# A change to a kernel

A Trainium2 kernel in raw Bass. Each change is traced through the code before it is run; then its result is given, and at the end why.

## The inputs

The reference program's inputs, by name, type and shape:

~~~text
L0_attn_x: float32 [8, 512, 128]
L0_attn_Wq: float32 [128, 128]
L0_attn_Wk: float32 [128, 128]
L0_attn_Wv: float32 [128, 128]
L0_ffn_gate_w: float32 [32, 128]
L0_ffn_e_bias: float32 [32]
L0_ffn_up_w: float32 [32, 64, 128]
L0_ffn_down_w: float32 [32, 128, 64]
L0_ffn_shared_up_w: float32 [256, 128]
L0_ffn_shared_down_w: float32 [128, 256]
~~~

## The kernel

This version passes the check below. Parts that the changes do not touch are left out, as marked.

~~~python
from contextlib import ExitStack
import concourse.bass as bass
import numpy as np
from concourse import mybir
F32 = mybir.dt.float32
F32R = mybir.dt.float32r
BF16 = mybir.dt.bfloat16
ALU = mybir.AluOpType
ACT = mybir.ActivationFunctionType
AXX, AXXYZ = mybir.AxisListType.X, mybir.AxisListType.XYZ
P = 128
B, T, D = 8, 512, 128
TT = T // P
NT = B * TT
H, HD = 16, 8
QUAD = 4
NQ = H // QUAD
NE, EI = 32, 64
SI = 256
NG, GE = 8, 4
TOPG, TOPK = 4, 6
ROUTED_SCALE = 2.5
SLICES = NE * EI // P
EPS = P // EI
NSH = SI // P
# ... lines 26 to 32 left out
COPIES = 4
ROWS = COPIES * HD
MAX_PARTS = 3
TILES = TT * QUAD
# ... lines 37 to 39 left out
STORES = 8
LOADS = 2
MAXES = MAX_PARTS
# ... lines 43 to 49 stand in the diff
SC_AT = {}
DOWN_AT = {u: [] for u in range(UNITS)}
def place_scores():
    at = TILES + FIRST_AHEAD
# ... lines 54 to 61 stand in the diff
            at += n
            left -= n
    assert at == TILES * STEPS
# ... lines 65 to 75 left out
def build(nc, x, wqT, wkT, wvT, gateT, e_bias, upT, down, shared_upT, shared_down, rope, ident_d,
          expert_rows, head_rows, out):
    ctx = ExitStack()
    with ctx:
        def sb(name, shape, dt=F32):
            return ctx.enter_context(nc.sbuf_tensor(name, shape, dt))
        def sem(name):
            return ctx.enter_context(nc.semaphore(name))
# ... lines 84 to 86 left out
        xnT = sb("xnT", [P, B * T])
        wq = sb("wq", [P, D]); wk = sb("wk", [P, D]); wv = sb("wv", [P, D])
        gate = sb("gate", [P, NE]); ebias = sb("ebias", [P, NE])
# ... lines 90 to 103 stand in the diff
        v_aug = sb("v_aug", [P, 2, TT, H, VW])
        probs = sb("probs", [P, 2, QUAD, T])
        relu = sb("relu", [P, RELUS, T])
        gated = sb("gated", [P, 2, T])
        g = sb("g", [P, 2, T])
        sh = sb("sh", [P, NSH, T])
# ... lines 110 to 120 left out
        sig = sb("sig", [P, NT, NE])
# ... lines 122 to 125 left out
        msk = sb("msk", [P, TT, NE + 2]); etop = sb("etop", [P, TT, 8]); emark = sb("emark", [P, TT, NE + 2])
        wsum = sb("wsum", [P, 2, TT]); junk = sb("junk", [P, 1])
        bank = [ctx.enter_context(nc.psum_tensor(n, [P, 512], F32))
# ... lines 129 to 147 stand in the diff
        n_step = sem("n_step"); n_cut = sem("n_cut"); m_turned = sem("m_turned"); m_ready = sem("m_ready")
        t_done = sem("t_done"); probs_ready = sem("probs_ready")
        pv_done = sem("pv_done"); att_ready = sem("att_ready"); att_turned = sem("att_turned")
        rec_ready = sem("rec_ready"); atty_ready = sem("atty_ready")
        v_done = sem("v_done"); v_ready = sem("v_ready")
        gate_turned = sem("gate_turned")
        up_done = sem("up_done"); relu_ready = sem("relu_ready")
        gated_ready = sem("gated_ready"); g_ready = sem("g_ready")
        sh_done = sem("sh_done"); sh_relu = sem("sh_relu"); sh_ready = sem("sh_ready")
        down_done = sem("down_done"); shdown_done = sem("shdown_done")
# ... lines 158 to 176 stand in the diff
        def rows_of(h):
            return slice(h * ROWS, (h + 1) * ROWS)
        def max_rows_of(h):
# ... lines 180 to 183 left out
        def x_of(i):
            return x_first[:, i * TT:(i + 1) * TT, :] if i < FIRST_X else x_next[:]
        def proj_b(i, w):
            return st_b[w] if i == 0 else (pv_b, acc_b)[w] if i == 1 else up_b
        def wait(eng, semaphore, count):
            if count > 0:
                eng.wait_ge(semaphore, count)
        def cut_max(own, eng, s):
            own.wait_ge(s_read, (s + 1) * TILES)
            wait(own, m_turned, s)
            src = nmax[:, s % 2, :]
            eng.tensor_copy(n_parts[:, 0, :], src).then_inc(n_step, 1)
            own.wait_ge(n_step, s * MAX_PARTS + 1)
            eng.tensor_tensor(n_rest[:], src, n_parts[:, 0, :], ALU.subtract).then_inc(n_step, 1)
            own.wait_ge(n_step, s * MAX_PARTS + 2)
            eng.tensor_copy(n_parts[:, 1, :], n_rest[:]).then_inc(n_step, 1)
            own.wait_ge(n_step, s * MAX_PARTS + 3)
            eng.tensor_tensor(n_parts[:, 2, :], n_rest[:], n_parts[:, 1, :], ALU.subtract).then_inc(n_cut, 1)
        block = ctx.enter_context(nc.Block())
        @block.sync
        def _(sp):
            def load_x(i):
                if i > FIRST_X:
                    sp.wait_ge(xn_ready, i - 1)
                sp.dma_start(x_of(i), x[i * T:(i + 1) * T, :].rearrange("(t p) d -> p t d", p=P)).then_inc(x_ld[i], 16)
            def store_rows(b, w, heads, done):
                dram, copies = ((q_dram, Q_COPIES), (k_dram, K_COPIES))[w]
                t_at = slice(b * T, (b + 1) * T)
                for part, ready in ((0, hi_ready), (1, lo_ready)):
                    sp.wait_ge(ready, b * 2 + w + 1)
                    for c in copies[part]:
                        sp.dma_start(dram[heads, c, :, t_at],
                                     qk_parts[heads.start * HD:heads.stop * HD, w, part, :].bitcast(F32)).then_inc(done, 16)
            def store_parts(b):
                for w in range(2):
                    store_rows(b, w, slice(0, H), stored)
            def load_stack(b, j):
# ... lines 221 to 228 stand in the diff
                    sp.dma_start(stacks[:, j, w, :].bitcast(F32),
                                 dram[j * QUAD:(j + 1) * QUAD, :, :, t_at].rearrange("h c d t -> (h c d) t")
                                 ).then_inc(st_ld[j], 16)
            def load_max(s):
                sp.wait_ge(m_ready, s + 1)
                wait(sp, t_done, (s - 1) * TILES)
                for k in range(MAX_PARTS):
                    sp.dma_start(m_rows[k::ROWS, s % 2, :].rearrange("h (q t) -> h q t", t=P),
                                 m_parts[k * TILES:(k + 1) * TILES, :]).then_inc(m_ld[s % NQ], 16)
            def store_gates(b):
                sp.wait_ge(gT_ready, b + 1)
                sp.dma_start(gate_dram[b * NE:(b + 1) * NE, :], gT[:]).then_inc(gate_stored, 16)
            def load_gates(group):
                b, j = group // NQ, group % NQ
# ... lines 243 to 249 stand in the diff
                    sp.dma_start(gate_at[e * EI:(e + 1) * EI, group % RING, :, :],
                                 gate_dram[b * NE:(b + 1) * NE, :].rearrange("(j n e) t -> j e n t", n=GATES, e=EPS)[j, e]
                                 .partition_broadcast(EI)).then_inc(gate_ld[group % RING], 16)
            def load_residual(b):
                wait(sp, sum_ready, b)
                sp.dma_start(x_res[:], x[b * T:(b + 1) * T, :].rearrange("(t p) d -> p t d", p=P)
                             ).then_inc(x_res_ld, 16)
            def store_y(b):
                sp.wait_ge(y_ready, b + 1)
                sp.dma_start(out[b * T:(b + 1) * T, :].rearrange("(t p) d -> p t d", p=P),
# ... lines 260 to 284 stand in the diff
            for s in range(STEPS):
                b, j = s // NQ, s % NQ
                if s + 1 < STEPS:
# ... lines 288 to 302 left out
                if b + 1 < B:
                    sp.wait_ge(t_done, (s + 1) * TILES)
                    load_stack(b + 1, j)
            store_y(B - 1)
            sp.wait_ge(y_stored, B * 16)
        @block.gpsimd
        def _(pool):
            def set_v(i):
# ... lines 311 to 320 stand in the diff
                v, inv, p0, t0 = (ln[:, k, at] for k in range(4))
                step = [first]
                def then(ins):
                    step[0] += 1
                    ins.then_inc(ln_step, 1)
                    pool.wait_ge(ln_step, step[0])
                pool.wait_ge(var_ready, batches[-1] + 1)
                then(nc.gpsimd.tensor_scalar(v, mv[:, at, 1], 1.0, EPS_LN, ALU.mult, ALU.add))
                then(nc.gpsimd.tensor_tensor(p0, v, half[:, 0:n], ALU.pow))
                then(nc.gpsimd.tensor_tensor(t0, p0, p0, ALU.mult))
                then(nc.gpsimd.tensor_tensor(inv, t0, v, ALU.mult))
                then(nc.gpsimd.tensor_scalar(t0, inv, -0.5, 1.5, ALU.mult, ALU.add))
                then(nc.gpsimd.tensor_tensor(inv, p0, t0, ALU.mult))
            def normalise(i, tiles):
                if i < FIRST_X:
                    pool.wait_ge(x_ld[i], 16)
                if tiles[0] == 0:
                    wait(pool, xnT_psum, i - 1)
                for k in tiles:
                    t = i * TT + k
                    last = nc.gpsimd.tensor_scalar(xn[:, i % 2, k, :], x_of(i)[:, k, :], mv[:, t, 0:1], ln[:, 1, t:t + 1],
                                                   ALU.subtract, ALU.mult)
                    if k == TT - 1:
# ... lines 344 to 354 stand in the diff
                    nc.gpsimd.tensor_copy(qk_parts[:, w, 0, :], src).then_inc(hi_ready, 1)
                else:
                    pool.wait_ge(hi_ready, b * 2 + w + 1)
                    nc.gpsimd.tensor_tensor(qk_parts[:, w, 1, :], src, qk_parts[:, w, 0, :].bitcast(F32),
                                            ALU.subtract).then_inc(lo_ready, 1)
# ... lines 360 to 373 left out
            def finish(b):
                pool.wait_ge(sum_ready, b + 1)
                pool.wait_ge(atty_ready, (b + 1) * NQ)
                wait(pool, y_stored, b * 16)
                nc.gpsimd.tensor_tensor(y[:, 1, :], y[:, 0, :], att_y[:].rearrange("p t j c -> p (t j c)"),
                                        ALU.add).then_inc(y_ready, 1)
# ... lines 380 to 400 stand in the diff
                if kt == CUT_KT - 1 and NQ < q + 1 < STEPS:
                    cut_max(pool, nc.gpsimd, q + 1)
# ... lines 403 to 405 left out
                    split(b + 2, SPLIT_UNIT.index(n))
                if n in SQUARE_UNIT and b + 1 < B:
# ... lines 408 to 414 stand in the diff
            finish(B - 1)
# ... lines 416 to 432 stand in the diff
                if b < 2:
                    act.wait_ge(v_set, 2 * b + 2)
                wait(act, pv_done, (b - 1) * SLICES)
                nc.scalar.activation(v_aug[:, b % 2, :, :, 0:HD],
                                     up_b[:].rearrange("p (t h d) -> p t h d", t=TT, h=H), ACT.Copy).then_inc(v_ready, 1)
# ... lines 438 to 444 stand in the diff
                    act.wait_ge(m_ld[(s - 1) % NQ], ((s - 1) // NQ + 1) * (MAXES * 16))
                nc.scalar.activation(m_parts[:], up_b[0:MAX_PARTS * TILES, 0:P], ACT.Copy).then_inc(m_ready, 1)
            def gate_out(b):
                act.wait_ge(gate_turned, b + 1)
                wait(act, gate_stored, b * 16)
                nc.scalar.activation(gT[:, :], up_b[0:NE, :], ACT.Copy).then_inc(gT_ready, 1)
# ... lines 451 to 455 left out
            def relu_out(u):
                act.wait_ge(up_done, u + 1)
                wait(act, g_ready, u - RELUS + 1)
                nc.scalar.activation(relu[:, u % RELUS, :], up_b[:], ACT.Relu).then_inc(relu_ready, 1)
            def att_evac(q):
                act.wait_ge(pv_done, (q + 1) * TT)
                wait(act, att_turned, q)
# ... lines 463 to 484 stand in the diff
                    relu_out(u - 1)
                exponent(u, 0)
# ... lines 487 to 495 left out
                if b + 1 < B:
                    if n == V_UNIT and b:
                        v_out(b + 1)
                    if n in SH_UNIT:
                        shared_relu(b + 1, SH_UNIT.index(n))
# ... lines 501 to 509 stand in the diff
                    if n == LOGIT_UNIT:
                        logits_out(b + 2)
# ... lines 512 to 516 left out
        def _(dve):
            done = [0]
            def then(ins):
                done[0] += 1
                ins.then_inc(link, 1)
                dve.wait_ge(link, done[0])
            def stats_of(i):
                dve.wait_ge(x_ld[i], 16)
                at = i * TT if i < FIRST_X else 0
                for t in range(TT):
                    last = nc.vector.bn_stats(stats[:, at + t, :], x_of(i)[:, t, :])
                then(last)
            def moments(i):
                at = i * TT if i < FIRST_X else 0
                for t in range(TT):
                    last = nc.vector.bn_aggr(mv[:, i * TT + t, :], stats[:, at + t, :])
                return last
            def invert_first():
# ... lines 535 to 538 left out
                then(nc.vector.tensor_tensor(l4[2], l4[3], l4[1], ALU.add))
                then(nc.vector.tensor_scalar(l4[3], l4[2], 0.5, None, ALU.mult))
# ... lines 541 to 571 stand in the diff
                if piece == 0:
# ... lines 573 to 579 stand in the diff
                    nc.vector.tensor_tensor(pr(1), e4[:, :, :, 0], e4[:, :, :, 1], ALU.min)
                    nc.vector.tensor_tensor(pr(2), e4[:, :, :, 2], e4[:, :, :, 3], ALU.max)
# ... lines 582 to 588 left out
                elif piece == 2:
                    for t in range(TT):
                        last = nc.vector.max(out=gtop[:, t, :], in_=gsc[:, t, 0:NG])
                    then(last)
                    then(nc.vector.memset(gtop[:, :, TOPG:], LOW))
                elif piece == 3:
                    for t in range(TT):
                        last = nc.vector.match_replace(out=gmark[:, t, :], in_to_replace=gtop[:, t, :],
# ... lines 597 to 603 left out
                elif piece == 5:
                    for t in range(TT):
                        last = nc.vector.max(out=etop[:, t, :], in_=msk[:, t, 0:NE])
                    then(last)
                    then(nc.vector.memset(etop[:, :, TOPK:], LOW))
                elif piece == 6:
                    for t in range(TT):
                        last = nc.vector.match_replace(out=emark[:, t, :], in_to_replace=etop[:, t, :],
# ... lines 612 to 618 left out
                elif piece == 8:
                    then(nc.vector.reciprocal(wsum[:, 0, :], wsum[:, 1, :]))
                    then(nc.vector.tensor_scalar(wsum[:, 1, :], wsum[:, 0, :], ROUTED_SCALE, None, ALU.mult))
                    wait(dve, gate_turned, b)
# ... lines 623 to 629 stand in the diff
                if i == 0:
                    wait(dve, n_cut, s - 1)
                at = max_column(i)
                nc.vector.tensor_reduce(out=nmax[:, s % 2, at:at + 1], in_=sc_b[tile % SC_BANKS][:],
                                        op=ALU.max, axis=AXX, negate=True).then_inc(s_read, 1)
            def att_out(q):
# ... lines 636 to 642 left out
                nc.vector.tensor_tensor(att_y[:, :, j, :].rearrange("p t (h d) -> p t h d", d=HD),
                                        a4[:, :, 0:HD].rearrange("p (t h) d -> p t h d", h=QUAD),
                                        rec[:].rearrange("p (t h) -> p t h", h=QUAD).unsqueeze(3)
                                        .to_broadcast([P, TT, QUAD, HD]), ALU.mult).then_inc(atty_ready, 1)
            def add_residual(b):
                dve.wait_ge(x_res_ld, (b + 1) * 16)
                dve.wait_ge(down_done, (b + 1) * SLICES)
# ... lines 650 to 677 stand in the diff
                if n == SUM_UNIT and b:
                    add_residual(b - 1)
# ... lines 680 to 687 left out
                if b + FIRST_X < B:
                    if n == STATS_UNIT:
                        stats_of(b + FIRST_X)
                    if n == AGGR_UNIT:
# ... lines 692 to 698 stand in the diff
                if n in end and b + 1 < B:
                    route(b + 1, end[n])
            att_out(STEPS - 1)
            add_residual(B - 1)
# ... lines 703 to 726 stand in the diff
                    m = nc.tensor.matmul(up_b[:, t * NE:(t + 1) * NE], xnT[:, i * T + t * P:i * T + (t + 1) * P], gate[:],
                                         start=True, stop=True)
# ... lines 729 to 734 left out
            def shared_up(b, i):
                nc.tensor.matmul(up_b[:], sup[:, i * P:(i + 1) * P], xnT[:, b * T:(b + 1) * T],
                                 start=True, stop=True).then_inc(sh_done, 1)
# ... lines 738 to 742 left out
            def max_transpose(s):
# ... lines 744 to 746 left out
                nc.tensor.matmul(up_b[0:MAX_PARTS * TILES, 0:P], n_parts[:].rearrange("p k c -> p (k c)"),
                                 ident_b[:], start=True, stop=True).then_inc(m_turned, 1)
            def att_transpose(q):
                pe.wait_ge(att_ready, q + 1)
                for t in range(TT):
                    m = nc.tensor.transpose(up_b[:, t * P:(t + 1) * P], att_sb[:, t * P:(t + 1) * P], ident[:])
                m.then_inc(att_turned, 1)
# ... lines 754 to 764 stand in the diff
            def weights_max(u, h):
                j, kt = u // TT % NQ, u % TT
                if kt == 0 and h == 0:
# ... lines 768 to 775 stand in the diff
            def weights_product(u, h):
                j, kt = u // TT % NQ, u % TT
                nc.tensor.matmul(st_b[h % 2][:], stacks[rows_of(h), j, 1, kt * P:(kt + 1) * P],
                                 stacks[rows_of(h), j, 0, :], start=False, stop=True).then_inc(t_done, 1)
# ... lines 780 to 786 left out
            def pv(u):
                b, j, kt = u // SLICES, u // TT % NQ, u % TT
# ... lines 789 to 810 left out
            def shared_down(b, i):
                pe.wait_ge(sh_ready, b * NSH + i + 1)
                down_slice(sh[:, i, :], sdn[:, i, :], False, False).then_inc(shdown_done, 1)
            def expert_up(u):
                b, n, kt, q = u // SLICES, u % SLICES, u % TT, u // TT
# ... lines 816 to 824 left out
                if b + 1 < B:
                    if n == V_UNIT and b:
                        pe.wait_ge(v_ready, b + 2)
                    if n in SH_UNIT:
                        pe.wait_ge(sh_relu, (b + 1) * NSH + SH_UNIT.index(n) + 1)
# ... lines 830 to 888 stand in the diff
                if u:
                    pv(u - 1)
                wait(pe, relu_ready, u)
# ... lines 892 to 899 left out
                if b + 1 < B:
                    if n == V_UNIT and b:
                        make_v(b + 1)
                    if n in SH_UNIT:
                        shared_up(b + 1, SH_UNIT.index(n))
# ... lines 905 to 913 stand in the diff
                    if n == LOGIT_UNIT:
# ... lines 915 to 923 stand in the diff
                    for i in range(NSH):
                        shared_down(0, i)
# ... lines 926 to 933 left out
def kernel(L0_attn_x, L0_attn_Wq, L0_attn_Wk, L0_attn_Wv, L0_ffn_gate_w, L0_ffn_e_bias, L0_ffn_up_w,
# ... lines 935 to 942 left out
    rope = np.tile(np.stack([turn / np.sqrt(HD), turn], axis=1).reshape(2 * B, HD).T, (H, 1)).astype(np.float32)
# ... lines 944 to 969 left out
~~~

## The check

Each version is built for the chip and then run in the instruction-level simulator with its race detector on. The run must end, and the outputs must be finite and agree with the reference within bounds. A version can fail by a data race, a semaphore race, a deadlock, NaN or inf, wrong values, a read of memory that it has not written, or a refusal by the build. The simulator fills memory that was never written with NaN and refuses most reads of bytes that still belong to an earlier tile. The race detector takes semaphore waits and drains, with what follows from them, as order. Queue order serves between TensorE's matmuls and transposes, except in the row-tile case below; on another engine it does not order a compute instruction's write after an earlier compute instruction's read, whatever the distance. It also counts as data races, when nothing orders them, two engines on one PSUM bank and 32-partition quadrant, reads included; two matmuls from different row tiles of one tiling mode into one bank and quadrant; and two Pool instructions in which different Q7 cores both read or both write the same 16 partitions, the cores being counted from each operand's start partition. A wait on an engine's compute instruction covers its earlier compute instructions. Most reads of SBUF or PSUM bytes last written under another tensor's name are refused, padding included.

## Change 1, to the kernel above

~~~diff
--- before.py
+++ after.py
@@ -43,7 +43,7 @@
 LAG, FIRST_LAG = 2, 6
 SC_BANKS = 3
 AHEAD = 12
-FIRST_AHEAD = 4
+FIRST_AHEAD = 6
 FIRST_X = 3
 LN_STEPS = 6
 SC_HEAD = (2, 3, 0, 1)
@@ -54,8 +54,8 @@
     for u in range(UNITS):
         due = min(TILES * (u // TT + 1) + AHEAD + (u % TT + 1) * QUAD, TILES * STEPS)
         left = max(0, due - at)
-        if u < TT:
-            left = min(left, QUAD + 2)
+        if u < 2 * TT:
+            left = min(left, QUAD + 1)
         for couple in range(2):
             n = -(-left // (2 - couple))
             SC_AT[u, couple] = list(range(at, at + n))
@@ -90,14 +90,15 @@
         up = sb("up", [P, NE * EI]); dn = sb("dn", [P, SLICES, D])
         sup = sb("sup", [P, SI]); sdn = sb("sdn", [P, NSH, D])
         fac = sb("fac", [P, 2 * B])
-        w_rows = sb("w_rows", [P, 2, P]); low_fac = sb("low_fac", [P, 2]); low_row = sb("low_row", [P, 2])
-        ident = sb("ident", [P, P])
+        w_rows = sb("w_rows", [P, 2, 2, P]); low_fac = sb("low_fac", [P, 2]); low_row = sb("low_row", [P, 2])
+        sign_fac = sb("sign_fac", [P, 2]); low_part = sb("low_part", [P, 2, T])
+        ident = sb("ident", [P, P]); blank = sb("blank", [P, P]); blank_out = sb("blank_out", [P, 1])
         gate_at = sb("gate_at", [P, RING, GATES, T])
         x_first = gate_at[:].rearrange("p r g t -> p (r g t)").rearrange("p (n d) -> p n d", d=D)
         x_next = sb("x_next", [P, TT, D]); xn = sb("xn", [P, 2, TT, D])
         stats = sb("stats", [P, TT * FIRST_X, 6]); mv = sb("mv", [P, NT, 2])
         ln = sb("ln", [P, 4, NT]); half = sb("half", [P, NT])
-        qk32 = sb("qk32", [P, 2, B * T])
+        qk32 = sb("qk32", [P, 2, 2, T])
         stacks = sb("stacks", [P, NQ, 2, T], F32R)
         qk_parts = sb("qk_parts", [P, 2, 2, T], F32R)
         x_res = sb("x_res", [P, TT, D])
@@ -129,19 +130,22 @@
                 for n in ("sc0", "sc1", "sc2", "st0", "st1", "pv", "upb", "acc")]
         sc_b, st_b, pv_b, up_b, acc_b = bank[0:SC_BANKS], bank[3:5], bank[5], bank[6], bank[7]
         x_ld = [sem(f"x_ld{i}") for i in range(B)]
-        id_ld = sem("id_ld"); w_ld = sem("w_ld"); w2_ld = sem("w2_ld"); x_res_ld = sem("x_res_ld")
+        id_ld = sem("id_ld"); w_ld = sem("w_ld"); w2_ld = sem("w2_ld")
+        up_ld = sem("up_ld"); dn_ld = sem("dn_ld"); x_res_ld = sem("x_res_ld")
         st_ld = [sem(f"st_ld{j}") for j in range(NQ)]
         m_ld = [sem(f"m_ld{j}") for j in range(NQ)]
         gate_ld = [sem(f"gate_ld{i}") for i in range(RING)]
-        stored_1 = sem("stored_1"); stored_2 = sem("stored_2"); stored = sem("stored")
+        stored_2 = sem("stored_2"); stored = sem("stored")
         gate_stored = sem("gate_stored"); y_stored = sem("y_stored")
         ones_ready = sem("ones_ready"); half_ready = sem("half_ready"); v_set = sem("v_set")
         ident_ready = sem("ident_ready"); rows_ready = sem("rows_ready"); low_ready = sem("low_ready")
+        blank_ready = sem("blank_ready"); sigmoid_set = sem("sigmoid_set"); exp_set = sem("exp_set")
         link = sem("link"); var_ready = sem("var_ready"); std_ready = sem("std_ready"); ln_step = sem("ln_step")
         xn_first = sem("xn_first"); xn_ready = sem("xn_ready"); xnT_psum = sem("xnT_psum"); xnT_ready = sem("xnT_ready")
+        xnT_half = sem("xnT_half")
         logit_psum = sem("logit_psum"); exp_ready = sem("exp_ready"); sig_ready = sem("sig_ready")
         route_step = sem("route_step"); gates_ready = sem("gates_ready"); gT_ready = sem("gT_ready")
-        rows_psum = sem("rows_psum"); stack_low = sem("stack_low"); stack_set = sem("stack_set")
+        rows_psum = sem("rows_psum"); rows_high = sem("rows_high"); stack_set = sem("stack_set"); stack_1 = sem("stack_1")
         proj_ready = sem("proj_ready"); qk32_ready = sem("qk32_ready")
         hi_ready = sem("hi_ready"); lo_ready = sem("lo_ready")
         s_done = sem("s_done"); s_read = sem("s_read")
@@ -158,19 +162,20 @@
         sum_ready = sem("sum_ready"); y_ready = sem("y_ready")
         ATT_KT, MAX_KT, CUT_KT = 1, 2, 1
         X_UNIT, V_UNIT, Q_UNIT, K_UNIT, SH_UNIT, GATE_UNIT, LOGIT_UNIT = 0, 3, 4, 8, (7, 11), 12, 15
-        V1_UNIT, GATE0_UNIT = 1, 3
+        V1_UNIT, GATE0_UNIT, X2_UNIT, Q2_UNIT = 0, 4, 1, 3
         SHDOWN_UNIT = (4, 6)
         SQUARE_UNIT, SPLIT_UNIT = (7, 15), (5, 6, 9, 10)
         SUM_UNIT, Y_UNIT = 2, 3
         STATS_UNIT, AGGR_UNIT, LN_UNIT, NORM_UNIT = 10, 11, 11, (12, 13, 14, 14)
         ROUTE_MID, ROUTE_END = {3: 2, 4: 3, 7: 5, 8: 6}, {0: 0, 2: 1, 6: 4, 8: 7, 10: 8}
         ROUTE1_MID, ROUTE1_END = {6: 2, 7: 3, 8: 5, 10: 6}, {4: 0, 5: 1, 7: 4, 10: 7, 11: 8}
-        ROUTE0_FIRST, ROUTE0_MID, ROUTE0_END = 4, {1: 5, 2: 7}, {0: 4, 1: 6, 2: 8}
-        ROUTE_AT = (0, 3, 6, 8, 9, 12, 14, 15, 19, 21)
-        ROUTE_PIECES, ROUTE_STEPS = len(ROUTE_AT) - 1, ROUTE_AT[-1]
-        WARM_FIRST, WARM_COPY, WARM_CHAIN = 30, 6, 10
-        BESIDE = (("v", 0), ("shared", 0), ("shared", 1), ("x", 1), ("q", 1), ("k", 1), ("logits", 1))
-        NW1, NW2, NUP, NALL = 4, 3, 5, 7
+        ROUTE0_MID, ROUTE0_END = {0: 2, 1: 4, 2: 6, 3: 8}, {0: 3, 1: 5, 2: 7}
+        SIGMOIDS = 2
+        WARM_FIRST, WARM_COPY, WARM_CUT, WARM_AHEAD = 15, 3, 2, 3
+        BESIDE = (("q", 0), ("k", 0), ("rows", 1), ("rows", 0), ("v", 0), ("shared", 0), ("shared", 1), ("x", 1), ("q", 1))
+        BEHIND = {1: ("k", 1), 2: ("logits", 1)}
+        NW1, NW2, NUP, NDN = 4, 3, 2, 2
+        XN_HALF = T // 2
         Q_COPIES, K_COPIES = ((0, 1), (2, 3)), ((0, 2), (1, 3))
         def head_at(i):
             return SC_HEAD[i % QUAD], i // QUAD
@@ -221,8 +226,6 @@
                 t_at = slice(b * T, (b + 1) * T)
                 if b:
                     sp.wait_ge(stored, b * (STORES * 16))
-                elif j == 1:
-                    sp.wait_ge(stored_1, STORES * 16)
                 else:
                     sp.wait_ge(stored_2, STORES * 16)
                 for w, dram in ((0, q_dram), (1, k_dram)):
@@ -243,7 +246,7 @@
                 if j == 0:
                     sp.wait_ge(gate_stored, (b + 1) * 16)
                 if group == 0:
-                    sp.wait_ge(xn_first, 1)
+                    sp.wait_ge(xn_first, TT)
                     sp.wait_ge(xn_ready, FIRST_X - 1)
                 wait(sp, g_ready, (group - RING + 1) * GATES)
                 for e in range(EPS):
@@ -260,25 +263,22 @@
                              y[:, 1, :].rearrange("p (t d) -> p t d", d=D)).then_inc(y_stored, 16)
             load_x(0)
             sp.dma_start(ident[:], ident_d).then_inc(id_ld, 16)
-            for dst, src in ((wq, wqT), (wk, wkT), (fac, rope), (gate, gateT)):
+            for dst, src in ((wk, wkT), (wq, wqT), (fac, rope), (gate, gateT)):
                 sp.dma_start(dst[:], src).then_inc(w_ld, 16)
             load_x(1)
+            load_x(2)
             for dst, src in ((wv, wvT), (sup, shared_upT)):
                 sp.dma_start(dst[:], src).then_inc(w2_ld, 16)
             sp.dma_start(ebias[:], e_bias.partition_broadcast(P)).then_inc(w2_ld, 16)
-            load_x(2)
             for half_at in (slice(0, NE * EI // 2), slice(NE * EI // 2, NE * EI)):
-                sp.dma_start(up[:, half_at], upT[:, half_at]).then_inc(w2_ld, 16)
-            store_rows(0, 0, slice(QUAD, 2 * QUAD), stored_1)
-            store_rows(0, 1, slice(QUAD, 2 * QUAD), stored_1)
-            store_rows(0, 0, slice(2 * QUAD, H), stored_2)
-            load_stack(0, 1)
-            store_rows(0, 1, slice(2 * QUAD, H), stored_2)
+                sp.dma_start(up[:, half_at], upT[:, half_at]).then_inc(up_ld, 16)
+            for w in range(2):
+                store_rows(0, w, slice(2 * QUAD, H), stored_2)
             load_max(0)
             load_stack(0, 2)
             load_stack(0, 3)
-            sp.dma_start(sdn[:], shared_down.rearrange("(n p) d -> p n d", p=P)).then_inc(w2_ld, 16)
-            sp.dma_start(dn[:], down.rearrange("(n p) d -> p n d", p=P)).then_inc(w2_ld, 16)
+            sp.dma_start(sdn[:], shared_down.rearrange("(n p) d -> p n d", p=P)).then_inc(dn_ld, 16)
+            sp.dma_start(dn[:], down.rearrange("(n p) d -> p n d", p=P)).then_inc(dn_ld, 16)
             store_parts(1)
             load_x(FIRST_X)
             load_residual(0)
@@ -311,10 +311,15 @@
                 nc.gpsimd.memset(v_aug[:, i], 0.0).then_inc(v_set, 1)
                 pool.wait_ge(v_set, 2 * i + 1)
                 nc.gpsimd.memset(v_aug[:, i, :, :, HD:HD + 1], 1.0).then_inc(v_set, 1)
-            def replicate(w):
-                nc.gpsimd.tensor_copy(w_rows[:, w, :].rearrange("p (h c d) -> p h c d", c=COPIES, d=HD),
-                                      (wq, wk)[w][:, 0:QUAD * HD].rearrange("p (h d) -> p h d", d=HD).unsqueeze(2)
+            def replicate(j, w):
+                nc.gpsimd.tensor_copy(w_rows[:, j, w, :].rearrange("p (h c d) -> p h c d", c=COPIES, d=HD),
+                                      (wq, wk)[w][:, j * QUAD * HD:(j + 1) * QUAD * HD]
+                                      .rearrange("p (h d) -> p h d", d=HD).unsqueeze(2)
                                       .to_broadcast([P, QUAD, COPIES, HD])).then_inc(rows_ready, 1)
+            def second_stack(w):
+                pool.wait_ge(rows_high, 4 if w else 6)
+                rows = stacks[:, 1, w, :]
+                nc.gpsimd.tensor_tensor(rows, low_part[:, w, :], rows.bitcast(F32), ALU.add).then_inc(stack_1, 1)
             def inverse_std(batches, first):
                 at = slice(batches[0] * TT, (batches[-1] + 1) * TT)
                 n = at.stop - at.start
@@ -344,11 +349,10 @@
                         last.then_inc(xn_ready, 1)
             def split(b, k):
                 w, part = k // 2, k % 2
-                src = qk32[:, w, b * T:(b + 1) * T]
+                src = qk32[:, w, b % 2, :]
                 if part == 0:
                     pool.wait_ge(qk32_ready, b * 2 + w + 1)
                     if b == 1:
-                        pool.wait_ge(stored_1, STORES * 16)
                         pool.wait_ge(stored_2, STORES * 16)
                     elif b:
                         pool.wait_ge(stored, (b - 1) * (STORES * 16))
@@ -380,21 +384,25 @@
             nc.gpsimd.memset(ones[:], 1.0).then_inc(ones_ready, 1)
             nc.gpsimd.memset(half[:], -0.5).then_inc(half_ready, 1)
             pool.wait_ge(w_ld, NW1 * 16)
-            replicate(0)
-            replicate(1)
-            pool.wait_ge(xn_first, 1)
+            for j in range(2):
+                for w in (1, 0):
+                    replicate(j, w)
             set_v(0)
             pool.wait_ge(half_ready, 1)
-            inverse_std((1, 2), 0)
+            inverse_std((1,), 0)
+            normalise(1, range(TT))
             for k in range(4):
                 split(0, k)
-            normalise(1, range(TT))
+            second_stack(1)
+            second_stack(0)
             for i in range(NSH):
                 square(0, i)
+            set_v(1)
+            inverse_std((2,), LN_STEPS)
             normalise(2, range(TT))
-            set_v(1)
             for k in range(4):
                 split(1, k)
+            cut_max(pool, nc.gpsimd, 1)
             for u in range(UNITS):
                 b, n, kt, q = u // SLICES, u % SLICES, u % TT, u // TT
                 gating(u)
@@ -408,7 +416,7 @@
                     square(b + 1, SQUARE_UNIT.index(n))
                 if b + FIRST_X < B:
                     if n == LN_UNIT:
-                        inverse_std((b + FIRST_X,), (b + 1) * LN_STEPS)
+                        inverse_std((b + FIRST_X,), (b + FIRST_X - 1) * LN_STEPS)
                     tiles = [k for k in range(TT) if NORM_UNIT[k] == n]
                     if tiles:
                         normalise(b + FIRST_X, tiles)
@@ -416,17 +424,30 @@
         @block.scalar
         def _(act):
             def turned_out(i):
+                n = XN_HALF if i == 0 else T
                 act.wait_ge(xnT_psum, i + 1)
-                nc.scalar.activation(xnT[:, i * T:(i + 1) * T], up_b[:], ACT.Copy).then_inc(xnT_ready, 1)
+                nc.scalar.activation(xnT[:, i * T:i * T + n], up_b[:, 0:n], ACT.Copy).then_inc(xnT_ready, 1)
+            def stack_high(j, w):
+                act.wait_ge(rows_psum, 2 * j + 2 - w)
+                act.wait_ge(low_ready, 1)
+                src = (pv_b, acc_b)[w]
+                nc.scalar.activation(stacks[:, j, w, :], src[:], ACT.Copy, scale=sign_fac[:, w:w + 1]).then_inc(rows_high, 1)
+                if j:
+                    nc.scalar.activation(low_part[:, w, :], src[:], ACT.Copy, scale=low_fac[:, w:w + 1]
+                                         ).then_inc(rows_high, 1)
             def rotate(i, w):
                 act.wait_ge(proj_ready, i * 2 + w + 1)
-                nc.scalar.activation(qk32[:, w, i * T:(i + 1) * T], proj_b(i, w)[:], ACT.Copy,
+                wait(act, lo_ready, (i - 2) * 2 + w + 1)
+                nc.scalar.activation(qk32[:, w, i % 2, :], proj_b(i, w)[:], ACT.Copy,
                                      scale=fac[:, i * 2 + w:i * 2 + w + 1]).then_inc(qk32_ready, 1)
             def logits_out(i):
                 act.wait_ge(logit_psum, i + 1)
                 tiles = sig[:, i * TT:(i + 1) * TT, :].rearrange("p t e -> p (t e)")
+                if i < SIGMOIDS:
+                    nc.scalar.activation(tiles, up_b[:, 0:TT * NE], ACT.Sigmoid).then_inc(sig_ready, 1)
+                    return
                 nc.scalar.activation(tiles, up_b[:, 0:TT * NE], ACT.Exp, scale=-1.0).then_inc(exp_ready, 1)
-                act.wait_ge(exp_ready, i + 1)
+                act.wait_ge(exp_ready, i - SIGMOIDS + 1)
                 nc.scalar.activation(tiles, tiles, ACT.Copy, bias=1.0).then_inc(sig_ready, 1)
             def v_out(b):
                 act.wait_ge(v_done, b + 1)
@@ -438,7 +459,8 @@
             def shared_relu(b, i):
                 act.wait_ge(sh_done, b * NSH + i + 1)
                 wait(act, shdown_done, (b - 1) * NSH + i + 1)
-                nc.scalar.activation(sh[:, i, :], up_b[:], ACT.Relu).then_inc(sh_relu, 1)
+                src = up_b if b else st_b[i]
+                nc.scalar.activation(sh[:, i, :], src[:], ACT.Relu).then_inc(sh_relu, 1)
             def max_rows(s):
                 act.wait_ge(m_turned, s + 1)
                 if s:
@@ -463,22 +485,29 @@
                 nc.scalar.activation(att_sb[:], pv_b[:], ACT.Copy).then_inc(att_ready, 1)
             act.wait_ge(var_ready, 1)
             nc.scalar.activation(ln[:, 1, 0:TT], ln[:, 0, 0:TT], ACT.Sqrt).then_inc(std_ready, 1)
+            act.wait_ge(blank_ready, 1)
+            nc.scalar.activation(blank_out[:], blank[:, 0:1], ACT.Sigmoid).then_inc(sigmoid_set, 1)
             turned_out(0)
-            rotate(0, 0)
-            rotate(0, 1)
+            stack_high(0, 1)
+            stack_high(0, 0)
             logits_out(0)
-            for kind, i in BESIDE:
+            for kind, i in BESIDE + (("max", 0),) + tuple(BEHIND.values()):
                 if kind == "v":
                     v_out(i)
                 elif kind == "shared":
                     shared_relu(0, i)
                 elif kind == "x":
                     turned_out(i)
+                elif kind == "rows":
+                    stack_high(1, i)
                 elif kind in ("q", "k"):
                     rotate(i, "qk".index(kind))
                 elif kind == "logits":
                     logits_out(i)
-            max_rows(0)
+                elif kind == "max":
+                    max_rows(0)
+            act.wait_ge(sigmoid_set, 1)
+            nc.scalar.activation(blank_out[:], blank[:, 0:1], ACT.Exp).then_inc(exp_set, 1)
             for u in range(UNITS):
                 b, n, kt, q = u // SLICES, u % SLICES, u % TT, u // TT
                 if u:
@@ -501,9 +530,9 @@
                     if n == GATE_UNIT:
                         gate_out(b + 1)
                 if b + 2 < B:
-                    if n == X_UNIT:
+                    if n == (X_UNIT if b else X2_UNIT):
                         turned_out(b + 2)
-                    if n == Q_UNIT:
+                    if n == (Q_UNIT if b else Q2_UNIT):
                         rotate(b + 2, 0)
                     if n == K_UNIT:
                         rotate(b + 2, 1)
@@ -541,31 +570,33 @@
                 then(nc.vector.reciprocal(l4[1], l4[3]))
             def normalise_first():
                 for t in range(TT):
-                    last = nc.vector.tensor_scalar(xn[:, 0, t, :], x_of(0)[:, t, :], mv[:, t, 0:1], ln[:, 1, t:t + 1],
-                                                   ALU.subtract, ALU.mult)
-                last.then_inc(xn_first, 1)
+                    nc.vector.tensor_scalar(xn[:, 0, t, :], x_of(0)[:, t, :], mv[:, t, 0:1], ln[:, 1, t:t + 1],
+                                            ALU.subtract, ALU.mult).then_inc(xn_first, 1)
             def low_rows():
                 by_copy = ident[:].rearrange("p (h c d) -> p h c d", c=COPIES, d=HD)
                 nc.vector.tensor_reduce(out=low_row[:, 0:1], in_=by_copy[:, :, 2:4, :], op=ALU.add, axis=AXXYZ)
-                then(nc.vector.tensor_reduce(out=low_row[:, 1:2], in_=by_copy[:, :, 1::2, :], op=ALU.add, axis=AXXYZ))
+                return nc.vector.tensor_reduce(out=low_row[:, 1:2], in_=by_copy[:, :, 1::2, :], op=ALU.add, axis=AXXYZ)
+            def low_factors():
                 dve.wait_ge(w_ld, NW1 * 16)
-                nc.vector.tensor_tensor(low_fac[:], low_row[:], fac[:, 0:2], ALU.mult).then_inc(low_ready, 1)
-            def first_stack(w):
-                dve.wait_ge(rows_psum, w + 1)
-                dve.wait_ge(low_ready, 1)
-                src, rows = (pv_b, acc_b)[w], stacks[:, 0, w, :]
-                nc.vector.tensor_scalar(rows, src[:], low_fac[:, w:w + 1], None, ALU.mult).then_inc(stack_low, 1)
-                dve.wait_ge(stack_low, w + 1)
-                nc.vector.scalar_tensor_tensor(rows, src[:], fac[:, w:w + 1], rows.bitcast(F32), ALU.mult, ALU.subtract
+                then(nc.vector.tensor_tensor(low_fac[:], low_row[:], fac[:, 0:2], ALU.mult))
+                nc.vector.scalar_tensor_tensor(sign_fac[:], low_fac[:], -2.0, fac[:, 0:2], ALU.mult, ALU.add
+                                               ).then_inc(low_ready, 1)
+            def first_turned():
+                dve.wait_ge(xnT_psum, 1)
+                nc.vector.tensor_copy(xnT[:, XN_HALF:T], up_b[:, XN_HALF:T]).then_inc(xnT_half, 1)
+            def first_stack(w, columns):
+                dve.wait_ge(rows_high, 2 - w)
+                src, rows = (pv_b, acc_b)[w][:, columns], stacks[:, 0, w, columns]
+                nc.vector.scalar_tensor_tensor(rows, src, low_fac[:, w:w + 1], rows.bitcast(F32), ALU.mult, ALU.add
                                                ).then_inc(stack_set, 1)
             def apart(out_at, src, scalar, op):
                 return nc.vector.tensor_scalar(out_at, src, scalar, 0.0, op, ALU.max, accum_out=junk[:])
+            routed = [0]
             def route(b, piece):
-                count = [ROUTE_AT[piece]]
                 def then(ins):
-                    count[0] += 1
+                    routed[0] += 1
                     ins.then_inc(route_step, 1)
-                    dve.wait_ge(route_step, b * ROUTE_STEPS + count[0])
+                    dve.wait_ge(route_step, routed[0])
                 tiles = slice(b * TT, (b + 1) * TT)
                 e4 = sc[:].rearrange("p t (g e) -> p t g e", e=GE)
                 pr = lambda n: pair[:, n, :, :]
@@ -573,7 +604,8 @@
                     dve.wait_ge(sig_ready, b + 1)
                     if b == 0:
                         dve.wait_ge(w2_ld, NW2 * 16)
-                    then(nc.vector.reciprocal(sig[:, tiles, :], sig[:, tiles, :]))
+                    if b >= SIGMOIDS:
+                        then(nc.vector.reciprocal(sig[:, tiles, :], sig[:, tiles, :]))
                     then(nc.vector.tensor_tensor(sc[:], sig[:, tiles, :],
                                                  ebias[:, :].unsqueeze(1).to_broadcast([P, TT, NE]), ALU.add))
                     nc.vector.tensor_tensor(pr(0), e4[:, :, :, 0], e4[:, :, :, 1], ALU.max)
@@ -623,7 +655,6 @@
                     nc.vector.tensor_tensor(gates[:], tmp[:],
                                             wsum[:, 1, :].unsqueeze(2).to_broadcast([P, TT, NE]), ALU.mult
                                             ).then_inc(gates_ready, 1)
-                assert count[0] == ROUTE_AT[piece + 1]
             def row_max(tile):
                 s, i = tile // TILES, tile % TILES
                 dve.wait_ge(s_done, tile + 1)
@@ -650,28 +681,33 @@
                 wait(dve, y_ready, b)
                 nc.vector.tensor_tensor(y[:, 0, :], acc_b[:], x_res[:].rearrange("p t d -> p (t d)"),
                                         ALU.add).then_inc(sum_ready, 1)
+            nc.vector.memset(blank[:], 1.0).then_inc(blank_ready, 1)
             nc.vector.memset(gsc[:, :, NG:], LOW)
             nc.vector.memset(msk[:, :, NE:], LOW)
             stats_of(0)
             then(moments(0))
             nc.vector.tensor_scalar_add(ln[:, 0, 0:TT], mv[:, 0:TT, 1], EPS_LN).then_inc(var_ready, 1)
             dve.wait_ge(id_ld, 16)
-            low_rows()
+            then(low_rows())
             invert_first()
             normalise_first()
-            for i in (1, 2):
-                stats_of(i)
-                moments(i).then_inc(var_ready, 1)
-            nc.vector.tensor_copy(ident_b[:], ident[:]).then_inc(ident_ready, 1)
-            first_stack(0)
-            first_stack(1)
+            low_factors()
+            first_turned()
+            stats_of(1)
+            moments(1).then_inc(var_ready, 1)
+            first_stack(1, slice(0, T))
+            first_stack(0, slice(0, P))
+            first_stack(0, slice(P, T))
             for i in range(TILES):
                 row_max(i)
+            nc.vector.tensor_copy(ident_b[:], ident[:]).then_inc(ident_ready, 1)
             cut_max(dve, nc.vector, 0)
+            route(0, 0)
             for i in range(FIRST_AHEAD):
-                if i < ROUTE0_FIRST:
-                    route(0, i)
                 row_max(TILES + i)
+            stats_of(2)
+            moments(2).then_inc(var_ready, 1)
+            route(0, 1)
             for u in range(UNITS):
                 b, n, kt, q = u // SLICES, u % SLICES, u % TT, u // TT
                 mid, end = (ROUTE_MID, ROUTE_END) if b else (ROUTE1_MID, ROUTE1_END)
@@ -692,7 +728,7 @@
                         moments(b + FIRST_X).then_inc(var_ready, 1)
                 for tile in SC_AT[u, 1]:
                     row_max(tile)
-                if kt == CUT_KT and q + 1 <= NQ:
+                if kt == CUT_KT and 0 < q and q + 1 <= NQ:
                     cut_max(dve, nc.vector, q + 1)
                 if b == 0 and n in ROUTE0_END:
                     route(0, ROUTE0_END[n])
@@ -703,24 +739,26 @@
         @block.tensor
         def _(pe):
             def transpose_x(i):
-                if i == 0:
-                    pe.wait_ge(xn_first, 1)
-                else:
+                if i:
                     pe.wait_ge(xn_ready, i)
                 for t in range(TT):
+                    if i == 0:
+                        pe.wait_ge(xn_first, t + 1)
                     last = nc.tensor.transpose(up_b[:, t * P:(t + 1) * P], xn[:, i % 2, t, :], ident[:])
                 last.then_inc(xnT_psum, 1)
             def project(i, w):
                 pe.wait_ge(xnT_ready, i + 1)
                 nc.tensor.matmul(proj_b(i, w)[:], (wq, wk)[w][:], xnT[:, i * T:(i + 1) * T],
                                  start=True, stop=True).then_inc(proj_ready, 1)
-            def project_rows(w):
-                pe.wait_ge(rows_ready, w + 1)
-                nc.tensor.matmul((pv_b, acc_b)[w][:], w_rows[:, w, :], xnT[:, 0:T], start=True, stop=True
+            def project_rows(j, w):
+                pe.wait_ge(rows_ready, 2 * j + 2 - w)
+                if j:
+                    pe.wait_ge(stack_set, 1 if w else 3)
+                nc.tensor.matmul((pv_b, acc_b)[w][:], w_rows[:, j, w, :], xnT[:, 0:T], start=True, stop=True
                                  ).then_inc(rows_psum, 1)
             def warm(n, to):
                 for _ in range(n):
-                    nc.tensor.transpose(to[:, 0:P], ident[:], ident[:])
+                    nc.tensor.matmul(to[:, 0:P], blank[:], blank[:], start=True, stop=True)
             def logits(i):
                 pe.wait_ge(xnT_ready, i + 1)
                 for t in range(TT):
@@ -754,11 +792,14 @@
             def score(tile):
                 s, i = tile // TILES, tile % TILES
                 h, qt = head_at(i)
-                if i == 0:
-                    if s == 0:
-                        pe.wait_ge(stack_set, 2)
+                if s == 0:
+                    if i in (0, QUAD):
+                        pe.wait_ge(stack_set, 2 if i == 0 else 3)
+                elif i == 0:
+                    if s == 1:
+                        pe.wait_ge(stack_1, 2)
                     else:
-                        pe.wait_ge(st_ld[s % NQ], (s // NQ + (s % NQ > 0)) * (LOADS * 16))
+                        pe.wait_ge(st_ld[s % NQ], (s // NQ + (s % NQ > 1)) * (LOADS * 16))
                 wait(pe, s_read, tile - SC_BANKS + 1)
                 nc.tensor.matmul(sc_b[tile % SC_BANKS][:], stacks[rows_of(h), s % NQ, 0, qt * P:(qt + 1) * P],
                                  stacks[rows_of(h), s % NQ, 1, :], start=True, stop=True).then_inc(s_done, 1)
@@ -768,8 +809,6 @@
                     pe.wait_ge(m_ld[j], (u // SLICES + 1) * (MAXES * 16))
                 if u == 0 and h == 0:
                     pe.wait_ge(ones_ready, 1)
-                if u == 0 and h < 2:
-                    pe.wait_ge(qk32_ready, h + 1)
                 wait(pe, probs_ready, u * QUAD + h - 1)
                 nc.tensor.matmul(st_b[h % 2][:], ones[max_rows_of(h), :], m_rows[max_rows_of(h), u // TT % 2, :],
                                  start=True, stop=False)
@@ -830,59 +869,65 @@
                     if n == GATE_UNIT:
                         pe.wait_ge(gT_ready, b + 2)
                 if b + 2 < B:
-                    if n == X_UNIT:
+                    if n == (X_UNIT if b else X2_UNIT):
                         pe.wait_ge(xnT_ready, b + 3)
-                    if n == Q_UNIT:
+                    if n == (Q_UNIT if b else Q2_UNIT):
                         pe.wait_ge(qk32_ready, 2 * (b + 2) + 1)
                     if n == K_UNIT:
                         pe.wait_ge(qk32_ready, 2 * (b + 2) + 2)
                     if n == LOGIT_UNIT:
-                        pe.wait_ge(exp_ready, b + 3)
+                        pe.wait_ge(exp_ready, b + 3 - SIGMOIDS)
                 nc.tensor.matmul(up_b[:], up[:, n * P:(n + 1) * P], xnT[:, b * T:(b + 1) * T],
                                  start=True, stop=True).then_inc(up_done, 1)
             def beside(kind, i):
                 if kind == "v":
                     pe.wait_ge(w2_ld, NW2 * 16)
-                    pe.wait_ge(exp_ready, 1)
+                    pe.wait_ge(sig_ready, 1)
                     make_v(i)
                 elif kind == "shared":
-                    if i == 0:
-                        pe.wait_ge(v_ready, 1)
-                    else:
-                        pe.wait_ge(sh_relu, i)
-                    shared_up(0, i)
+                    pe.wait_ge(qk32_ready, i + 1)
+                    nc.tensor.matmul(st_b[i][:], sup[:, i * P:(i + 1) * P], xnT[:, 0:T],
+                                     start=True, stop=True).then_inc(sh_done, 1)
                 elif kind == "x":
-                    pe.wait_ge(sh_relu, NSH)
+                    pe.wait_ge(v_ready, 1)
                     transpose_x(i)
+                elif kind == "rows":
+                    project_rows(1, i)
                 elif kind in ("q", "k"):
-                    pe.wait_ge(stack_set, 2)
+                    if i:
+                        pe.wait_ge(rows_high, 6 if kind == "q" else 4)
                     project(i, "qk".index(kind))
                 elif kind == "logits":
+                    pe.wait_ge(m_ready, 1)
                     logits(i)
+            pe.wait_ge(blank_ready, 1)
+            warm(WARM_FIRST, sc_b[0])
             pe.wait_ge(id_ld, 16)
-            warm(WARM_FIRST, sc_b[0])
             transpose_x(0)
             warm(WARM_COPY, sc_b[0])
             pe.wait_ge(w_ld, NW1 * 16)
+            pe.wait_ge(xnT_half, 1)
             pe.wait_ge(xnT_ready, 1)
-            project_rows(0)
-            project_rows(1)
-            project(0, 0)
-            project(0, 1)
+            project_rows(0, 1)
+            project_rows(0, 0)
             logits(0)
             for i in range(TILES // 2):
                 score(2 * i)
                 score(2 * i + 1)
-                for kind, k in BESIDE[i:i + 1]:
-                    beside(kind, k)
-            pe.wait_ge(exp_ready, 2)
+                beside(*BESIDE[i])
+            beside(*BESIDE[TILES // 2])
+            pe.wait_ge(sh_relu, NSH)
+            warm(WARM_CUT, st_b[0])
+            pe.wait_ge(xnT_ready, 2)
             max_transpose(0)
-            pe.wait_ge(qk32_ready, 4)
-            warm(WARM_CHAIN, acc_b)
             for i in range(FIRST_AHEAD):
                 score(TILES + i)
-            warm(WARM_CHAIN, acc_b)
-            pe.wait_ge(m_ready, 1)
+                if i in BEHIND:
+                    beside(*BEHIND[i])
+                else:
+                    warm(WARM_AHEAD, st_b[0])
+            pe.wait_ge(sig_ready, 2)
+            pe.wait_ge(qk32_ready, 4)
             for u in range(UNITS):
                 b, n, kt, q = u // SLICES, u % SLICES, u % TT, u // TT
                 couple(u, 0)
@@ -905,9 +950,9 @@
                     if n == GATE_UNIT:
                         gate_transpose(b + 1)
                 if b + 2 < B:
-                    if n == X_UNIT:
+                    if n == (X_UNIT if b else X2_UNIT):
                         transpose_x(b + 2)
-                    if n == Q_UNIT:
+                    if n == (Q_UNIT if b else Q2_UNIT):
                         project(b + 2, 0)
                     if n == K_UNIT:
                         project(b + 2, 1)
@@ -915,9 +960,9 @@
                         logits(b + 2)
                 couple(u, 1)
                 if u == 0:
-                    pe.wait_ge(w2_ld, NUP * 16)
+                    pe.wait_ge(up_ld, NUP * 16)
                 if u == FIRST_LAG:
-                    pe.wait_ge(w2_ld, NALL * 16)
+                    pe.wait_ge(dn_ld, NDN * 16)
                 for e in DOWN_AT[u]:
                     expert_down(e)
                 if u == FIRST_LAG:
~~~

### Trace

1. The hunks, in the order of the diff.
   - Constants: `FIRST_AHEAD` becomes 6; the `left` cap is `QUAD + 1` for the first 8 units.
   - SBUF: `w_rows` gains a stack index, `qk32` becomes two slots, and `sign_fac`, `low_part`, `blank`, `blank_out` are new.
   - Semaphores: `up_ld`, `dn_ld`, `blank_ready`, `xnT_half`, `rows_high`, `stack_1` and others are new; `stored_1` and `stack_low` go.
   - Schedule constants: `BESIDE`, `BEHIND` and the route maps change.
   - SP: load order; stack 1 of batch 0 is no longer stored or loaded; the up and down weights get their own semaphores.
   - Pool: `replicate(j, w)`, `second_stack`, start-up order, `cut_max` for s = 1.
   - ACT: `turned_out(0)` copies half of `up_b`; `stack_high`, the Sigmoid path and `max_rows` are placed anew.
   - DVE: `xn_first` per tile, `first_turned`, `first_stack` with columns, later `stats_of(2)`.
   - PE: warm-up from `blank`, `project_rows(j, w)`, `shared` into `st_b`, new waits.

2. Score placement: does the schedule still cover every tile? `at` starts at 16 + 6 = 22. For u = 0, due is 16 + 12 + 4 = 32, left is 10, capped to 5: tiles 22 to 26, split 3 and 2. For u = 1, due is 36 and the cap gives 27 to 31. The cap ends at u = 8, and from there due catches up; the last due is `TILES * STEPS`. The assertion holds.

3. Stores: `stored_2` is awaited at `STORES * 16` = 128. `store_rows` for w = 0, 1 has 2 parts with 2 copies each, so 8 DMAs of 16, which is 128. For j = 1 the first load now comes in batch 1, and `score` at s = 5 awaits (1 + 0) * 32. That agrees.

4. `rows_ready`: replicate order (0,1), (0,0), (1,1), (1,0) gives 1, 2, 3, 4. `project_rows` waits 2j + 2 - w: 1, 2, 3, 4. `rows_psum` is raised in the same order, and `stack_high` uses the same formula. Counts agree.

5. `rows_high`: (0,1) gives 1, (0,0) gives 2, (1,1) gives 3 and 4, (1,0) gives 5 and 6. `first_stack` waits 2 - w, so DVE reads `acc_b` after ACT has finished it, while ACT may be on `pv_b`, another bank. `second_stack` waits 4 for w = 1 and 6 for w = 0. Both ACT writes (`stacks`, `low_part`) come before the Pool read. `project_rows(1, 1)` waits `stack_set` 1 and `project_rows(1, 0)` waits 3, so DVE is finished with each bank before PE writes it again.

6. Values of the stack: `sign_fac` = fac - 2 * low_fac, so -fac in low copies and +fac in high ones. ACT writes ±hi as F32R; adding low_fac * src gives src * fac - hi in low copies and hi + 0 in high ones. `low_fac` is waited on through `then`, and `low_ready` orders ACT. This keeps the high/low split.

7. `score(0)` waits `stack_set` 2: K whole and Q columns 0 to 127. Tiles 0 to 3 have qt = 0. At i = 4 it waits 3. DVE writes columns 128 on meanwhile, disjoint from the read bytes. Closed.

8. `qk32` slots: `rotate(2, 0)` waits `lo_ready` 1, which follows the Pool reads of slot 0 for w = 0. `rotate(0, w)` needs no wait. Closed.

9. First turned copy: who touches `up_b` after `transpose_x(0)`? PE raises `xnT_psum` on the fourth transpose. ACT does:
   `act.wait_ge(xnT_psum, i + 1)` with i = 0, then `activation(xnT[:, 0:256], up_b[:, 0:256], ACT.Copy)` with `xnT_ready`.
   DVE does:
   `dve.wait_ge(xnT_psum, 1)`, then `tensor_copy(xnT[:, XN_HALF:T], up_b[:, XN_HALF:T])` with `xnT_half`.
   The SBUF outputs are disjoint. `up_b` is one tensor of `[P, 512]` F32, 512 * 4 = 2048 bytes per partition, so columns 0 to 255 and 256 to 511 lie in one bank, and both reads span all four quadrants.

10. Is there an order between those two reads by another path? DVE before `first_turned`: `low_factors` waits `w_ld` and its own link; earlier waits are `id_ld`, `x_ld[0]` and whatever `invert_first` awaits, such as ACT's Sqrt. None can follow ACT's `turned_out(0)`: `w_ld`, `id_ld` and `x_ld[0]` come from SP's first loads, the link from DVE itself, and `invert_first` comes before DVE raises `xn_first`, on which `turned_out(0)` depends. In the other direction ACT before `turned_out(0)` waits `var_ready` 1, `blank_ready` 1 and `xnT_psum` 1. The PE transposes wait on `xn_first` only, and DVE raised that before `first_turned`. Neither engine waits on `xnT_ready` or `xnT_half` before its read; only PE waits on those, later. The reads are unordered. The Trainium skill's PSUM page says a ScalarE read and a VectorE read of one bank and quadrant collide even at disjoint columns. The check counts that as a data race.

11. Remaining start-up places. `project(0, w)` to `st_b` is read by `rotate`; `shared` writes `st_b[i]` after `qk32_ready` i + 1; `warm` into `st_b[0]` follows `sh_relu` 2. `project(1, 0)` writes `pv_b` after `rows_high` 6; `project(1, 1)` writes `acc_b` after 4 was passed. `logits(1)` writes `up_b` after `m_ready` 1. These close.

12. Could it hang first? Pool `cut_max(1)` needs `s_read` 32, reached with unit 1. DVE's first tile of s = 2 waits `n_cut` 1, already met by the s = 0 cut. `var_ready` 3 follows `stats_of(2)`, which needs 6 scores of step 1; `score(16)` needs `stack_1` 2, raised by Pool before it waits `var_ready` 3. ACT's order x1, q1, max, k1, logits matches PE's. No cycle shows.

13. `blank` is written by a DVE memset of all columns, and `blank_ready` precedes both the ACT and PE reads. `ident_b` is now copied before `cut_max`, and `max_transpose(0)` comes after. No unwritten read shows.

14. Weighing: the counts, values and start-up waits hold where printed. The one fault is the pair of simultaneous reads of `up_b` by ACT and DVE, unordered on every schedule and met in the first batch. The forecast is a data race reported as a PSUM bank conflict.

Verdict before the run: it fails with a data race (chance of passing: 4 in 100).

### Result

The version failed with a data race.

~~~text
PsumBankConflict: PSUM bank conflict (core 0): Activation READ(upb) and the earlier DVE READ(upb) both use PSUM bank 6, partitions 0-31, and nothing orders them: the earlier instruction is DVE instruction #26 and engine Activation is only synchronized with DVE instructions through #23.
Prior Instruction I-3770 : DVE TensorCopy wait:S[xnT_psum]>=1 out=[dt.float32@xnT_set+256:[[4096, 128], [1, 256]]] in=[dt.float32@upb_set+256:[[512, 128], [1, 256]]]  update:S[xnT_half]++1
Current Instruction I-1817 : ACT Activation wait:S[xnT_psum]>=1 out=[dt.float32@xnT_set:[[4096, 128], [1, 256]]] in=[dt.float32@upb_set:[[512, 128], [1, 256]], 0, 1, 0] func=ActivationFunctionType.Copy  update:S[xnT_ready]++1
~~~

## Trying a fix

Steps 9 and 10 found this. The current instruction, ACT I-1817, reads `upb+0`; the prior one, DVE I-3770 (#26), reads `upb+256`. Both wait only for `xnT_psum` 1 and use bank 6, while ACT knows DVE through #23. Separate banks keep the shared copy.

~~~diff
--- before.py
+++ after.py
@@ -584,5 +584,5 @@
             def first_turned():
                 dve.wait_ge(xnT_psum, 1)
-                nc.vector.tensor_copy(xnT[:, XN_HALF:T], up_b[:, XN_HALF:T]).then_inc(xnT_half, 1)
+                nc.vector.tensor_copy(xnT[:, XN_HALF:T], acc_b[:, XN_HALF:T]).then_inc(xnT_half, 1)
             def first_stack(w, columns):
                 dve.wait_ge(rows_high, 2 - w)
@@ -745,5 +745,6 @@
                     if i == 0:
                         pe.wait_ge(xn_first, t + 1)
-                    last = nc.tensor.transpose(up_b[:, t * P:(t + 1) * P], xn[:, i % 2, t, :], ident[:])
+                    to = acc_b if i == 0 and t * P >= XN_HALF else up_b
+                    last = nc.tensor.transpose(to[:, t * P:(t + 1) * P], xn[:, i % 2, t, :], ident[:])
                 last.then_inc(xnT_psum, 1)
             def project(i, w):
~~~

Tiles 2 and 3 of batch 0 go to `acc_b`, which only DVE reads then; ACT reads tiles 0 and 1 in `up_b`. `xnT_psum` covers all four transposes. PE waits for `xnT_half` 1 before `project_rows(0, 1)` overwrites `acc_b`, and no count or allocation changes. The main risk is a second fault in the many start-up changes that this conflict hid. Chance of passing: 78 in 100.

The patched version passed the check.

The pass confirms that separate banks close the reported pair, and that no further fault shows in this check; the patched version was not run on a chip. The patch cures the fault: ACT and DVE still share the copy, with no wait added, and nothing of the change is given up. `acc_b` is occupied only until `xnT_half`, which PE already awaited. The printed start-up code shows no other such pair. The other hunks passed together, so none is proven alone.

## Why change 1 failed

The rule that decides the case: two engines on one PSUM bank and quadrant need an order, reads included, at disjoint columns too. It comes from the check's terms and the Trainium skill's PSUM page. Before the change, ACT alone copied all of `up_b[:]`. A chip could be harmed: that page reports an error and mostly wrong data for colliding ScalarE and VectorE reads. Whether these two overlap in time there is not run.

The trace in hindsight. Step 9 found the two readers of one bank, and step 10 decided the case by showing that no path orders them.

Step 10 has one false phrase: "The PE transposes wait on `xn_first` only". On the PE queue `pe.wait_ge(blank_ready, 1)` and `pe.wait_ge(id_ld, 16)` also come before `transpose_x(0)`. Neither wait orders the ACT read against the DVE copy, so the conclusion stands.

Step 2 misplaces the point where `due` is met. With five tiles a unit, `at` reaches 52 at u = 5, which is `due` for that unit, and units 6 and 7 need only four tiles each. The schedule has therefore caught up before the cap ends at u = 8, and the assertion still holds.

Step 10 also leaned on the partly omitted `invert_first`; the failing run, which reports the pair as unordered, settles that doubt. The pass of the patched version agrees with the closures of steps 3 to 8 and 11 to 13 as far as that check reaches.

To carry over. When a PSUM evacuation is split between ScalarE and VectorE, check the bank and quadrant of each source as well as the disjoint columns. Where the two reads share a bank and quadrant, look for an order between them; one shared producer semaphore gives none.
